# A change to a kernel

A Trainium2 kernel in raw Bass. Each change is traced through the code before it is run; then its result is given, and at the end why.

## The inputs

From the reference program:

~~~python
kernel_name = 'mk_prb_d2_jaxref_r8_60b62a'
~~~

The reference program's inputs, by name, type and shape:

~~~text
L0_attn_hidden_states: float32 [8, 512, 128]
L0_attn_wq: float32 [128, 128]
L0_attn_bq: float32 [128]
L0_attn_wk: float32 [128, 128]
L0_attn_bk: float32 [128]
L0_attn_wv: float32 [128, 128]
L0_attn_bv: float32 [128]
L0_attn_wo: float32 [128, 128]
L0_attn_bo: float32 [128]
L0_ffn_w_router: float32 [128, 8]
L0_ffn_w1: float32 [8, 128, 512]
L0_ffn_b1: float32 [8, 512]
L0_ffn_w2: float32 [8, 512, 128]
L0_ffn_b2: float32 [8, 128]
L1_attn_g1: float32 [128]
L1_attn_Wq: float32 [1024, 128]
L1_attn_Wkv: float32 [128, 128]
L1_attn_Wout: float32 [128, 1024]
L1_attn_g2: float32 [128]
L1_ffn_w_gate: int32 [384, 128]
L1_ffn_w_up: int32 [384, 128]
L1_ffn_w_down: int32 [128, 384]
~~~

## The kernel

This version passes the check below. Parts that the changes do not touch are left out, as marked.

~~~python
from contextlib import ExitStack
import concourse.bass as bass
from concourse import mybir
ALU = mybir.AluOpType
ACT = mybir.ActivationFunctionType
AX = mybir.AxisListType
F32 = mybir.dt.float32
F32R = mybir.dt.float32r
BF16 = mybir.dt.bfloat16
I32 = mybir.dt.int32
U32 = mybir.dt.uint32
P = 128
B = 8
T = 512
E = 128
NT = T // P
EPS = 1e-5
NEG = -1e30
LOWEST = -3e38
H0, D0 = 16, 8
HG = 4
G = H0 // HG
ROW_KLO, ROW_QLO, ROW_MAX = 8, 16, 24
ROW_SUMLO = 4
QSCALE0 = D0 ** -0.5
BAND = [(0, 384, 0, 128), (0, 512, 0, 0), (0, 512, 1, 0), (128, 384, 1, 0)]
BAND_T = [(0, 384, 0), (0, 512, 384), (0, 512, 896), (128, 384, 1408)]
HALF0 = 896
PV_ORDER = (1, 2, 0, 3)
NE, F0 = 8, 512
FC = F0 // P
TT = B * NT
TURN_B = 4
TURNS_B = -(-(TT + NE - 1) // TURN_B)
NS = TURNS_B * TURN_B
AT_B1, AT_W2, AT_B2, EXPERT = F0, F0 + FC, 2 * F0 + FC, 2 * F0 + FC + E
INV = 8
ROUNDER = 1.5 * 2 ** 23
PAD = TT // 2
H1, D1 = 16, 64
NP = H1 // 2
QB, PB = 3, 4
QSCALE1, NORM_EPS, ROOT_SCALE = 16.0, 1e-12, 4.0
HID = 384
HC = HID // P
DEQUANT = 1.0 / 127.0
DR, AR = 3, 2
PER_N = dict(n_full=11, n_free=11, own=6, var=1, veps=1, rstd=1, xn=1, xcopied=1, halved=8, parted=8,
# ... lines 49 to 55 stand in the diff
PER_C = dict(squared=6, d_full=24, d_free=23, a_full=35, a_free=35, own=24, var=1, veps=1, rstd=1,
             sums=6, lens=6, q_n=6, h1=3, masked=24, pv=4, g_free=2, inverted=1, fin=1, stored=16)
CREDITED = dict(d_free=1, a_free=1, g_free=1, sums=1, h1=1, r_free=1, added=1, n_free=1, parted=1, q_max=1, xcopied=1, stored=1, pv=1,
                xt_free=1, y_full=1, y_free=1, staged=2, out0=1, out1=1, out2=1, out3=1)
N_POOL, N_SETUP, N_SETUP_ALL, N_FIRST, N_LATER = 23, 17, 19, 29, 10
N_LATE = 38
N_SORT = 9
class Signal:
    def __init__(self, ctx, nc, phase, name, per):
        self.name = f"{phase}_{name}"
        self.sem = ctx.enter_context(nc.semaphore(self.name))
        self.most = 0
        self.per, self.credit, self.n = per, CREDITED.get(name, 0), 0
    def add(self, k):
        self.n += k
        self.most = max(self.most, self.n)
        return k
    def restart(self):
        self.n = 0
    def at(self, b, k):
        return b * self.per + (k + self.credit)
class Ring:
    def __init__(self, full, free, slots):
        self.full, self.free, self.slots = full, free, slots
        self.number = {}
    def fillable(self, b, what):
        n = self.number.setdefault(what, len(self.number))
        return self.free.at(b, max(n - len(self.slots) + 1, 0))
    def slot(self, what):
        return self.slots[self.number[what] % len(self.slots)]
    def filled(self, b, what):
        return self.full.at(b, self.number[what] + 1)
    def before(self, b, what):
        return self.free.at(b, self.number[what])
    def emptied(self, b, what, before=0):
        return self.free.at(b, max(self.number[what] + 1 - before, 0))
def two_layers(nc, x, wq, bq, wk, bk, wv, bv, wo, bo, w_router, w1, b1, w2, b2,
               g1, wq1_t, wkv1_t, wout1_t, g2, w_gate_t, w_up_t, w_down_t, tokens_x, slots_y, out):
    x_d = x.rearrange("b (i p) e -> p b i e", p=P)
    out_d = out.rearrange("b (i p) e -> b p i e", p=P)
    with ExitStack() as ctx:
        def sb(name, shape, dt=F32):
            return ctx.enter_context(nc.sbuf_tensor(name, shape, dt))
        def sem(name):
            return ctx.enter_context(nc.semaphore(name))
# ... lines 101 to 106 stand in the diff
        bv_all, bo_all, g2_all = sb("bv_all", [P, E]), sb("bo_all", [P, E]), sb("g2_all", [P, E])
        g1_col = sb("g1_col", [P, 1])
        router_sb = sb("router_sb", [P, NE])
        wq1_sb = sb("wq1_sb", [P, H1 * D1])
        wkv1_sb = sb("wkv1_sb", [P, 2 * D1])
        wout1_sb = sb("wout1_sb", [P, NP, E])
        wffn = sb("wffn", [P, 3, HID])
        ident = sb("ident", [P, P])
        qlo_neg, klo_neg, ones_row, sumlo_neg = (sb(n, [P, 1]) for n in ("qlo_neg", "klo_neg", "ones_row", "sumlo_neg"))
        rows4 = sb("rows4", [P, 4, HG])
        masks = sb("masks", [P, 2, T], BF16)
        rev_e = sb("rev_e", [P, NT, NE])
        pick_sum = sb("pick_sum", [P, HG, 32])
        spread = sb("spread", [P, NP, P], F32R)
        x_all = sb("x_all", [P, B, NT, E])
        xn_all = sb("xn_all", [P, TT, E])
        gate_all = sb("gate_all", [P, TT, NE])
        wgt_all = sb("wgt_all", [P, TT])
        slots, slots_now = sb("slots", [P, TT], U32), sb("slots_now", [P, NT], U32)
        tokens, tokens_now = sb("tokens", [P, NS], U32), sb("tokens_now", [P, TURN_B], U32)
        xn, xn_t = sb("xn", [P, NT, E]), sb("xn_t", [P, T])
        stats, mv = sb("stats", [P, NT, 6]), sb("mv", [P, NT, 2])
        veps, rstd = sb("veps", [P, NT]), sb("rstd", [P, NT])
        exponents = sb("exponents", [P, NT + H1])
        full, hi = sb("full", [P, T]), sb("hi", [P, T], F32R)
        k_rows, q_rows = sb("k_rows", [P, G, T], F32R), sb("q_rows", [P, G, T], F32R)
        q_max = sb("q_max", [P, 2, T], F32R)
        rows = sb("rows", [P, H0, T], F32R)
        v_aug = sb("v_aug", [P, NT, H0, 32])
        dump = sb("dump", [P, 2, T], BF16)
        mx = sb("mx", [P, HG, NT])
        m_cols = sb("m_cols", [P, NT, HG, 32])
        arena = sb("arena", [P, 16384])
        o_raw, o_t = sb("o_raw", [P, T]), sb("o_t", [P, T])
        rden = sb("rden", [P, NT, HG])
        o_n, acc = sb("o_n", [P, NT, E]), sb("acc", [P, NT, E])
# ... lines 143 to 149 left out
        experts = arena[:, 0:NE * EXPERT].rearrange("p (e n) -> p e n", e=NE)
        b_at = NE * EXPERT
        staged = arena[:, b_at:b_at + TURN_B * EXPERT].rearrange("p (u n) -> p u n", u=TURN_B)
        sort_at = b_at + EXPERT
        b_at += TURN_B * EXPERT
        hidden = arena[:, b_at:b_at + 2 * F0].rearrange("p (u c t) -> p u c t", u=2, c=FC)
        at_tile = arena[:, b_at:b_at + TT * NS].rearrange("p (t s) -> p t s", t=TT)
        x_in = arena[:, b_at + 1024:b_at + 1536].rearrange("p (u e) -> p u e", u=TURN_B)
        x_t = arena[:, b_at + 1536:b_at + 1792].rearrange("p (u t) -> p u t", u=2)
        y_out = arena[:, b_at + 1792:b_at + 2304].rearrange("p (u e) -> p u e", u=TURN_B)
# ... lines 160 to 191 left out
        ones, before, steps = sort_view(P), sort_view(P), sort_view(TT)
# ... lines 193 to 211 left out
        s_x0, s_x, s_pool, s_set, s_phase = sem("first_x_in"), sem("x_in"), sem("pool_setup"), sem("dve_setup"), sem("phase_done")
        n_first, n_later, n_pool, n_set = [0], [0], [0], [0]
        def signals(phase, per):
# ... lines 215 to 219 left out
            if phase == "R":
                s["R"] = Ring(s["r_full"], s["r_free"], [banks_a[n][:, at:at + T] for n in range(AR) for at in (0, T)])
                return s
            if phase == "N":
                s["N"] = Ring(s["n_full"], s["n_free"], banks_d[2:])
                s["k_dma"] = [s["k_dma0"], s["k_dma1"], s["k_dma2"], s["k_dma3"]]
                return s
            s["D"] = Ring(s["d_full"], s["d_free"], banks_d if phase == "C" else banks_d[:2])
            if phase != "L":
                s["A"] = Ring(s["a_full"], s["a_free"], banks_a)
            return s
        SN, SL, SA = signals("N", PER_N), signals("L", PER_L), signals("A", PER_A)
        SB, SR, SC = signals("B", PER_B), signals("R", PER_R), signals("C", PER_C)
# ... lines 233 to 244 left out
        def _(pe):
            pe.wait_ge(s_pool, N_POOL)
            def mm(out, lhs, rhs, start=True, stop=True):
                return pe.matmul(out, lhs, rhs, start=start, stop=stop, skip_group_check=True)
            def turn(slot, tile_of, n=NT):
                return [pe.transpose(slot[:, i * P:(i + 1) * P], tile_of(i), ident[:]) for i in range(n)][-1]
            pe.wait_ge(s_set, N_SETUP)
            credit(pe, SA["pv"])
            def turn_x0(b):
                N = SN["N"]
                SN["n_full"].restart()
# ... lines 256 to 258 left out
            def project(b, which, g, w):
# ... lines 260 to 262 left out
                mm(N.slot((which, g))[:], w[:, g].rearrange("p h c d -> p (h c d)"), xn_t[:]).then_inc(N.full.sem, N.full.add(1))
            def project_v(b):
                N = SN["N"]
                pe.wait_ge(N.free.sem, N.fillable(b, "v"))
                [mm(N.slot("v")[:, i * P:(i + 1) * P], xn_t[:, i * P:(i + 1) * P], wv_sb[:])
                 for i in range(NT)][-1].then_inc(N.full.sem, N.full.add(1))
            def route(b):
                N = SN["N"]
                pe.wait_ge(N.free.sem, N.fillable(b, "logits"))
                [mm(N.slot("logits")[:, i * NE:(i + 1) * NE], xn_t[:, i * P:(i + 1) * P], router_sb[:])
                 for i in range(NT)][-1].then_inc(N.full.sem, N.full.add(1))
            def score_rows(s, t, b, g, i, heads):
# ... lines 275 to 279 left out
                for h in heads:
                    pe.wait_ge(D.free.sem, D.fillable(t, ("max", g, i, h)))
                    mm(D.slot(("max", g, i, h))[:, 0:many], q_rows[:, g, i * P:(i + 1) * P],
# ... lines 283 to 288 left out
            def attend(b, last):
                s = SA
                D, A = s["D"], s["A"]
                for name in ("d_full", "a_full", "pv"):
                    s[name].restart()
                def score_cols(g, h, half):
                    pe.wait_ge(A.free.sem, A.fillable(b, ("probs", HG * g + h, half)))
                    sl = A.slot(("probs", HG * g + h, half))
                    for j in (2 * half, 2 * half + 1):
                        first, many, at = BAND_T[j]
                        at += 128 if half == 0 else -HALF0
                        ins = mm(sl[:, at:at + many], rows[:, HG * g + h, j * P:(j + 1) * P],
                                 q_max[:, g % 2, first:first + many])
                    ins.then_inc(A.full.sem, A.full.add(1))
                def values(g, js):
# ... lines 304 to 307 left out
                    for j in js:
                        first, many, at = BAND_T[j]
                        for h in range(HG):
                            ins = mm(gather[32 * h:32 * h + 32, first:first + many], v_aug[:, j, HG * g + h, :],
                                     probs[:, (HG * g + h) % 8, at:at + many],
                                     start=(j == PV_ORDER[0]), stop=(j == PV_ORDER[-1]))
                    if js[-1] == PV_ORDER[-1]:
                        ins.then_inc(s["pv"].sem, s["pv"].add(1))
# ... lines 316 to 319 left out
                for g in range(G):
# ... lines 321 to 324 left out
                    for i in range(NT):
                        for heads, half in (((0, 1), 0), ((2,), 1), ((3,), None)):
# ... lines 327 to 331 left out
                            if g and i == 0 and half == 0:
                                pe.wait_ge(s["q_max"].sem, s["q_max"].at(b, g))
                            if half is not None:
                                score_cols(g, i, half)
# ... lines 336 to 357 left out
                        turn_x0(b + 1)
                values(G - 1, PV_ORDER)
                if not last:
                    project_v(b + 1)
                turn_out(G - 1)
                pe.wait_ge(D.free.sem, D.emptied(b, ("o.T", G - 1)))
                pe.wait_ge(D.free.sem, D.fillable(b, "heads.T"))
                turn(D.slot("heads.T"), lambda i: o_n[:, i, :]).then_inc(D.full.sem, D.full.add(1))
                pe.wait_ge(D.free.sem, D.emptied(b, "heads.T"))
                pe.wait_ge(D.free.sem, D.fillable(b, "attended"))
                [mm(D.slot("attended")[:, i * P:(i + 1) * P], o_t[:, i * P:(i + 1) * P], wo_sb[:])
                 for i in range(NT)][-1].then_inc(D.full.sem, D.full.add(1))
            turn_x0(0)
            for g in range(2):
                project(0, "k", g, wk_rep)
                project(0, "q", g, wq_rep)
            for i in range(NT):
                score_rows(SL, 0, 0, 0, i, range(HG))
            route(0)
            project_v(0)
            turn_max(SL, 0, 0)
            pe.wait_ge(s_later, 16 * N_LATER)
            with pe.Fori(0, B - 1) as b:
                attend(b, last=False)
            attend(B - 1, last=True)
            phase_end(pe, 1)
            s = SB
            pe.wait_ge(s_sort_const, 2)
            pe.wait_ge(s_sort, 1)
            mm(banks_d[0][:, 0:NE * TT], before, hot_e.rearrange("p e t -> p (e t)"))
            mm(banks_d[0][:, NE * TT:2 * NE * TT], ones, hot_e.rearrange("p e t -> p (e t)")).then_inc(s_rank, 1)
            for t in range(TT):
                if t % INV == 0:
                    pe.wait_ge(s_hot, t // INV + 1)
                    pe.wait_ge(s_rows, t // INV + 1)
                ins = mm(banks_d[2][:, 0:2 * NS], at_place[:, t], parts[:, t].rearrange("p a s -> p (a s)"),
# ... lines 394 to 430 stand in the diff
                s = SR
                R = s["R"]
                if behind:
                    pe.wait_ge(SC["a_free"].sem, SC["A"].emptied(b - 1, ("probs", NP - 1, 2)))
                for name, src, ready in (("xn.T", xn, s["xn"]), ("xa.T", xa, s["xa"])):
                    pe.wait_ge(ready.sem, ready.at(b, 1))
                    pe.wait_ge(R.free.sem, R.fillable(b, name))
                    turn(R.slot(name), lambda i: src[:, i, :]).then_inc(R.full.sem, R.full.add(1))
            def project_kv(b):
                R = SR["R"]
                pe.wait_ge(R.free.sem, R.emptied(b, "xa.T"))
                pe.wait_ge(R.free.sem, R.fillable(b, "k|v"))
                sl = R.slot("k|v")
                [mm(sl[:, i * P:(i + 1) * P], xa_t[:, i * P:(i + 1) * P], wkv1_sb[:])
                 for i in range(NT)][-1].then_inc(R.full.sem, R.full.add(1))
            def q_of(n, slot):
                return [mm(slot[:, i * P:(i + 1) * P], xa_t[:, i * P:(i + 1) * P], wq1_sb[:, n * P:(n + 1) * P])
                        for i in range(NT)][-1]
            def first_q(b):
                R = SR["R"]
                for n in range(2):
                    pe.wait_ge(R.free.sem, R.fillable(b, ("q", n)))
                    q_of(n, R.slot(("q", n))).then_inc(R.full.sem, R.full.add(1))
            def turn_k(b):
                s = SR
                R = s["R"]
                pe.wait_ge(s["k_n"].sem, s["k_n"].at(b, 1))
                for a in range(2):
                    pe.wait_ge(R.free.sem, R.fillable(b, ("k.T", a)))
                    turn(R.slot(("k.T", a)),
                         lambda i: k_nat[:, a, i].rearrange("p r d -> p (r d)").bitcast(F32)).then_inc(R.full.sem, R.full.add(1))
            def attend(b, last):
                s = SC
                D, A = s["D"], s["A"]
                for name in ("d_full", "a_full", "pv"):
                    s[name].restart()
                if not last:
                    SR["r_full"].restart()
# ... lines 469 to 471 left out
                def gate_up(c):
                    pe.wait_ge(A.free.sem, A.fillable(b, ("gu", c)))
                    sl = A.slot(("gu", c))
                    [mm(sl[:, n * T:(n + 1) * T], wffn[:, n, c * P:(c + 1) * P], xn_t[:])
                     for n in range(2)][-1].then_inc(A.full.sem, A.full.add(1))
                def turn_q(n):
# ... lines 478 to 483 left out
                    [pe.transpose(sl[:, c * T + i * P:c * T + (i + 1) * P],
                                  q_nat[:, n % 2, 2 * i + c].rearrange("p a d -> p (a d)").bitcast(F32), ident[:])
                     for c in range(2) for i in range(NT)][-1].then_inc(A.full.sem, A.full.add(1))
                def stacked(out, j, q):
                    mm(out, k_stack[:, 0, j * P:(j + 1) * P], q, stop=False)
                    return mm(out, k_stack[:, 1, j * P:(j + 1) * P], q, start=False)
# ... lines 490 to 504 left out
                def values1(n):
# ... lines 506 to 508 left out
                    [mm(sl[D1 * c:D1 * c + D1, j * P:T], v1[:, j, :], p_of(n, c, j), start=(j == 0), stop=(j == NT - 1))
                     for j in range(NT) for c in range(2)][-1].then_inc(D.full.sem, D.full.add(1))
                def sums1(m):
                    if m == 0:
                        pe.wait_ge(s["g_free"].sem, s["g_free"].at(b, 0))
                    for j in range(NT):
                        for h in range(HG):
                            ins = mm(gather[32 * h:32 * h + 32, j * P:T], pick_sum[:, m, :], p_of(2 * m + h // 2, h % 2, j),
                                     start=(m == 0 and j == 0), stop=(m == NP // 2 - 1 and j == NT - 1))
                    ins.then_inc(s["pv"].sem, s["pv"].add(1))
# ... lines 519 to 541 left out
                [mm(sl[:, i * P:(i + 1) * P], h1[:, c, i * P:(i + 1) * P],
# ... lines 543 to 547 left out
                def spread_sums(n):
                    pe.wait_ge(D.free.sem, D.fillable(b, ("1/sum", n)))
                    mm(D.slot(("1/sum", n))[:], spread[:, n, :], rsum_rows).then_inc(D.full.sem, D.full.add(1))
# ... lines 551 to 554 left out
                for n in range(NP):
# ... lines 556 to 558 left out
                    ins = [mm(gather[:, i * P:(i + 1) * P], o1[:, n, i * P:(i + 1) * P], wout1_sb[:, n, :],
                              start=(n == 0 and i == 0), stop=(n == NP - 1)) for i in range(NT)][-1]
                    if n == NP - 1:
                        ins.then_inc(D.full.sem, D.full.add(1))
# ... lines 563 to 569 left out
            with pe.Fori(0, B - 1) as b:
# ... lines 571 to 573 left out
        def _(sp):
# ... lines 575 to 590 left out
            first(bv_all[:], bv.rearrange("(a e) -> a e", a=1).to_broadcast([P, E]))
            sp.wait_ge(s_set, 5)
            def pad_k(b, g):
                s = SN
                s["k_dma"][g].restart()
# ... lines 596 to 604 left out
            for t, v in ((bo_all, bo), (g2_all, g2)):
                later(t[:], v.rearrange("(a e) -> a e", a=1).to_broadcast([P, E]))
# ... lines 607 to 613 left out
            with sp.Fori(0, B - 1) as b:
# ... lines 615 to 622 left out
            for dst, src in ((experts[:, :, 0:F0], w1.rearrange("e d f -> d e f")),
                             (experts[:, :, AT_B1:AT_W2], b1.rearrange("e (f c) -> f e c", c=FC)),
                             (experts[:, :, AT_W2:AT_B2], w2.rearrange("e (f c) d -> f e (c d)", c=FC)),
                             (experts[:, :, AT_B2:EXPERT], b2.rearrange("(a e) d -> a e d", a=1).to_broadcast([P, NE, E]))):
# ... lines 627 to 629 left out
            y_rows = slots_y.rearrange("(b u p) e -> u p b e", u=TURN_B, p=P)
            with sp.Fori(1, TURNS_B) as b:
                for u in range(TURN_B):
                    sp.wait_ge(s["y_free"].sem, s["y_free"].at(b, u - 3))
                    sp.dma_start(y_rows[u][:, bass.ds(b - 1, 1)].rearrange("p o e -> p (o e)"), y_out[:, u]).then_inc(s["out"][u].sem, s["out"][u].add(16))
            for u in range(TURN_B):
                sp.wait_ge(s["y_free"].sem, s["y_free"].at(TURNS_B - 1, u + 1))
                sp.dma_start(y_rows[u, :, TURNS_B - 1], y_out[:, u]).then_inc(s["out"][u].sem, 16)
# ... lines 638 to 640 left out
            with sp.Fori(0, B) as b:
                sp.wait_ge(s["fin"].sem, s["fin"].at(b, 1))
                sp.dma_start(out_d[bass.ds(b, 1)].rearrange("o p i e -> (o p) i e"), fin).then_inc(s["stored"].sem, s["stored"].add(16))
            sp.wait_ge(s["stored"].sem, 16 * B + 1)
        @block.gpsimd
        def _(pool):
            def step(ins):
                ins.then_inc(s_pool, 1)
# ... lines 649 to 660 left out
            step(pool.memset(ident[:], 0.0))
            keep(ident[:], ALU.not_equal, 1.0, 0, [[-1, P]], 1)
# ... lines 663 to 677 left out
            def x_root(b):
                for name in ("veps", "rstd", "xcopied"):
                    SN[name].restart()
                root(SN, 1, b)
            def keep_x(b):
                s = SN
                pool.wait_ge(s["xn"].sem, s["xn"].at(b, 1))
                pool.tensor_copy(xn_all[:, bass.ds(b * NT, NT), :], xn[:]).then_inc(s["xcopied"].sem, s["xcopied"].add(1))
            def attend(b, last):
                s = SA
                s["masked"].restart()
                for h in range(H0):
                    for half in range(2):
                        pool.wait_ge(s["A"].free.sem, s["A"].emptied(b, ("probs", h, half)))
                        apart(pool)
                        at = 256 if half == 0 else HALF0
                        v = arena[:, (h % 8) * 2 * HALF0 + at:(h % 8) * 2 * HALF0 + at + 1024] \
                            .rearrange("p (j t) -> p j t", j=2)[:, :, 0:P]
                        pool.affine_select(
                            out=v, in_=v, compare_op=ALU.is_ge, fill=0.0, base=0,
                            pattern=[[0, 2], [-1 if half == 0 else 1, P]], channel_multiplier=1 if half == 0 else -1).then_inc(s["masked"].sem, s["masked"].add(1))
# ... lines 699 to 705 left out
            def late(ins):
                ins.then_inc(s_late, 1)
# ... lines 708 to 716 left out
            with pool.Fori(0, B - 1) as b:
# ... lines 718 to 721 left out
            for ins in (
# ... lines 723 to 737 left out
                ins().then_inc(s_sort_const, 1)
# ... lines 739 to 752 left out
            def fetch_inputs(u):
                pool.indirect_dma_start(x_in[:, u, :], None, tokens_x, bass.IndirectOffsetOnAxis(
# ... lines 755 to 757 left out
            fetch_tokens(tokens[:, 0:TURN_B])
            pool.wait_ge(SB["turn"].sem, SB["turn"].at(0, 1))
            for u in range(TURN_B):
                fetch_inputs(u)
            SB["turn"].restart()
            with pool.Fori(1, TURNS_B) as b:
                for u in range(TURN_B):
                    pool.wait_ge(SB["in"][u].sem, SB["in"][u].at(b, 0))
                apart(pool)
                fetch_tokens(tokens[:, bass.ds(b * TURN_B, TURN_B)])
                for u in range(TURN_B):
                    pool.wait_ge(SB["turn"].sem, SB["turn"].at(b, 1))
                    pool.wait_ge(SB["xt_full"].sem, SB["xt_full"].at(b, u - 3))
                    apart(pool)
                    fetch_inputs(u)
            for u in range(TURN_B):
                SB["in"][u].add(16)
            for u in range(TURN_B):
                pool.wait_ge(SB["out"][u].sem, SB["out"][u].at(TURNS_B, 0))
            phase_end(pool, 2)
            def fetch_slots(b):
                s = SR
                s["picked"].restart()
                s["back"].restart()
                pool.wait_ge(s["added"].sem, s["added"].at(b, 0))
                apart(pool)
                pool.tensor_copy(slots_now[:], slots[:, bass.ds(b * NT, NT)]).then_inc(s["picked"].sem, s["picked"].add(1))
            def fetch(b, tiles_of):
# ... lines 786 to 788 left out
                for i in tiles_of:
                    pool.indirect_dma_start(y_back[:, i, :], None, slots_y, bass.IndirectOffsetOnAxis(
# ... lines 791 to 799 left out
            def attend(b, last):
                s = SC
                for name in ("veps", "rstd", "lens", "masked"):
                    s[name].restart()
                for name in () if last else ("veps", "rstd", "lens"):
                    SR[name].restart()
                for n in range(NP):
# ... lines 807 to 809 left out
                    for third, spans in enumerate((((0, 512),), ((896, 512),), ((1792, 256), (2304, 128)))):
                        pool.wait_ge(s["A"].free.sem, s["A"].emptied(b, ("probs", n, third)))
                        apart(pool)
                        for lo, gap in spans:
                            v = arena[:, at + lo:at + lo + 2 * gap].rearrange("p (j t) -> p j t", j=2)[:, :, 0:P]
                            ins = pool.affine_select(out=v, in_=v, compare_op=ALU.is_ge, fill=0.0, base=0,
                                                     pattern=[[0, 2], [1, P]], channel_multiplier=-1)
                        ins.then_inc(s["masked"].sem, s["masked"].add(1))
# ... lines 818 to 835 left out
            with pool.Fori(0, B - 1) as b:
# ... lines 837 to 839 left out
        def _(act):
# ... lines 841 to 849 left out
            def x_turned0(b):
                N = SN["N"]
                SN["halved"].restart()
# ... lines 853 to 864 left out
            def expl(b):
                s = SN
                s["lge"].restart()
                act.wait_ge(s["lg"].sem, s["lg"].at(b, 1))
                act.activation(lge[:], lg[:], ACT.Exp).then_inc(s["lge"].sem, s["lge"].add(1))
            def attend(b, last):
                s = SA
                A = s["A"]
                s["a_free"].restart()
                s["g_free"].restart()
                def out_rows(g):
# ... lines 876 to 878 left out
                    act.activation(o_raw[:], gather[:], ACT.Copy).then_inc(s["g_free"].sem, s["g_free"].add(1))
                for g in range(G):
                    ahead = g + 2 < G or not last
                    b_ahead = b + (g + 2) // G
                    for i in range(HG):
                        h = HG * g + i
                        for half in range(2):
                            act.wait_ge(A.full.sem, A.filled(b, ("probs", h, half)))
                            sl = A.slot(("probs", h, half))
                            if half == 0:
                                act.wait_ge(s["pv"].sem, s["pv"].at(b, max(g - 1, 0)))
                            act.activation(probs[:, h % 8, half * HALF0:(half + 1) * HALF0],
                                           sl[:, 128:1024] if half == 0 else sl[:, 0:HALF0], ACT.Exp).then_inc(A.free.sem, A.free.add(1))
                        if i == 0 and ahead:
                            halve(b_ahead, "k", (g + 2) % G, bk_col, 1.0)
                        if g > 1 and i == 0:
                            out_rows(g - 2)
                        if g + 1 == G and i == 2:
                            out_rows(g - 1)
                        if i == 2 and ahead:
                            halve(b_ahead, "q", (g + 2) % G, bq_col, QSCALE0)
                    if g == 1 and not last:
                        x_turned0(b + 1)
                if not last:
                    expl(b + 1)
                out_rows(G - 1)
            x_turned0(0)
            for g in range(2):
                halve(0, "k", g, bk_col, 1.0)
                halve(0, "q", g, bq_col, QSCALE0)
            expl(0)
            with act.Fori(0, B - 1) as b:
                attend(b, last=False)
            attend(B - 1, last=True)
            phase_end(act, 1)
            s = SB
            for t in range(0, TT, INV):
                act.wait_ge(s_tiled, t // INV + 1)
# ... lines 917 to 926 stand in the diff
            credit(act, SC["a_free"])
            def move_x(b):
                s = SR
                s["moved"].restart()
                act.wait_ge(s["r_full"].sem, s["R"].filled(b, "xn.T"))
                act.activation(xn_t[:], s["R"].slot("xn.T"), ACT.Copy).then_inc(s["moved"].sem, s["moved"].add(1))
            def move_kv(b):
                s = SR
                act.wait_ge(s["r_full"].sem, s["R"].filled(b, "k|v"))
                kv = tiles(s["R"].slot("k|v"))
                act.activation(v1, kv[:, :, D1:2 * D1], ACT.Copy)
                act.activation(kf, kv[:, :, 0:D1], ACT.Copy)
                act.activation(kn, kv[:, :, 0:D1], ACT.Square).then_inc(s["moved"].sem, s["moved"].add(1))
            def move_k(b):
                s = SR
                for a in range(2):
                    act.wait_ge(s["r_full"].sem, s["R"].filled(b, ("k.T", a)))
                    act.activation(k_stack[:, a, :], s["R"].slot(("k.T", a)), ACT.Copy).then_inc(s["moved"].sem, s["moved"].add(1))
            def first_squares(b):
                s = SR
                s["squared"].restart()
                for n in range(2):
                    act.wait_ge(s["r_full"].sem, s["R"].filled(b, ("q", n)))
                    if n:
                        act.wait_ge(s["sums"].sem, s["sums"].at(b, 2))
                    act.activation(q_sq.rearrange("p g d -> p (g d)"), s["R"].slot(("q", n)),
                                   ACT.Square).then_inc(s["squared"].sem, s["squared"].add(1))
            def attend(b, last):
                s = SC
                D, A = s["D"], s["A"]
                s["a_free"].restart()
                s["squared"].restart()
                def squares(n):
                    act.wait_ge(D.full.sem, D.filled(b, ("q", n)))
                    if n == 2:
                        act.wait_ge(SR["sums"].sem, SR["sums"].at(b, 3))
# ... lines 963 to 1002 left out
            with act.Fori(0, B - 1) as b:
# ... lines 1004 to 1006 left out
        def _(dve):
            def setup(ins):
                ins.then_inc(s_set, 1)
# ... lines 1010 to 1014 left out
            def row_stats(s, src, b):
                for i in range(NT):
                    ins = dve.bn_stats(stats[:, i, :], src(i))
                ins.then_inc(s["own"].sem, s["own"].add(1))
                dve.wait_ge(s["own"].sem, s["own"].at(b, s["own"].n))
                apart(dve)
                for i in range(NT):
                    ins = dve.bn_aggr(mv[:, i, :], stats[:, i, :])
                ins.then_inc(s["var"].sem, s["var"].add(1))
            def row_apply(s, k, src, dst, b):
                dve.wait_ge(s["rstd"].sem, s["rstd"].at(b, k))
                dve.wait_ge(s["var"].sem, s["var"].at(b, k))
                for i in range(NT):
                    ins = dve.tensor_scalar(dst[:, i, :], src(i), mv[:, i, 0:1], rstd[:, i:i + 1], ALU.subtract, ALU.mult)
                return ins
            credit(dve, SA["d_free"], SL["d_free"], SN["parted"])
            def x_of(b):
                return x_all[:, bass.ds(b, 1)].rearrange("p o i e -> p (o i) e")
            def x_stats(b):
                for name in ("own", "var"):
                    SN[name].restart()
                row_stats(SN, lambda i: x_of(b)[:, i, :], b)
            def normalise_x(b):
                s = SN
                for name in ("xn", "parted", "lg", "gate"):
                    s[name].restart()
# ... lines 1041 to 1053 left out
            def gate(b):
# ... lines 1055 to 1060 left out
                ins = dve.tensor_tensor(lg[:], lv, lmx[:].unsqueeze(2).to_broadcast([P, NT, NE]), ALU.subtract)
                ins.then_inc(N.free.sem, 1)
# ... lines 1063 to 1074 left out
                dve.tensor_tensor(gate_all[:, bass.ds(b * NT, NT)], hot[:],
# ... lines 1076 to 1101 left out
            def attend(b, last):
                s = SA
                D, A = s["D"], s["A"]
                for name in ("d_free", "own", "mcol", "q_max"):
                    s[name].restart()
# ... lines 1107 to 1151 left out
                ins = dve.tensor_tensor(acc[:], tiles(D.slot("attended")), bo_all[:].unsqueeze(1).to_broadcast([P, NT, E]), ALU.add)
                ins.then_inc(D.free.sem, D.free.add(1))
# ... lines 1154 to 1192 left out
            with dve.Fori(0, B - 1) as b:
# ... lines 1194 to 1199 left out
            def sorted_step(ins):
                ins.then_inc(s_sort, 1)
# ... lines 1202 to 1204 left out
            rank = banks_d[0][:, 0:NE * TT].rearrange("p (e t) -> p e t", e=NE)
            total = banks_d[0][:, NE * TT:2 * NE * TT].rearrange("p (e t) -> p e t", e=NE)
# ... lines 1207 to 1235 left out
            sorted_step(dve.tensor_scalar(tile_half, slot_f, -(P - 1) / 2, 1.0 / P, ALU.add, ALU.mult))
            dve.wait_ge(s_sort, n_sort[0])
            sorted_step(dve.tensor_scalar(tile_big, tile_half, ROUNDER, None, ALU.add))
            dve.wait_ge(s_sort, n_sort[0])
            sorted_step(dve.tensor_scalar(tile_f, tile_big, -ROUNDER, None, ALU.add))
            dve.wait_ge(s_sort, n_sort[0])
            sorted_step(dve.scalar_tensor_tensor(out=place, in0=tile_f, scalar=-float(P), in1=slot_f, op0=ALU.mult, op1=ALU.add))
            dve.wait_ge(s_sort, n_sort[0])
            for t in range(0, TT, INV):
                some = slice(t, t + INV)
                dve.tensor_tensor(at_tile[:, some], tile_no[:, 0:NS, 0].unsqueeze(1).to_broadcast([P, INV, NS]),
                                  tile_f[:, some].unsqueeze(2).to_broadcast([P, INV, NS]), ALU.is_equal).then_inc(s_tiled, 1)
                sorted_step(dve.tensor_tensor(at_place[:, some], column_no.unsqueeze(1).to_broadcast([P, INV, P]),
                                              place[:, some].unsqueeze(2).to_broadcast([P, INV, P]), ALU.is_equal))
                dve.wait_ge(s_tiled, t // INV + 1)
                dve.wait_ge(s_sort, n_sort[0])
                dve.tensor_tensor(tile_steps[:, some], at_tile[:, some], steps[:, some].unsqueeze(2).to_broadcast([P, INV, NS]),
                                  ALU.mult).then_inc(s_hot, 1)
            sorted_step(dve.tensor_tensor(end_e, base_e, many_tiles, ALU.add))
            dve.wait_ge(s_sort, n_sort[0])
            sorted_step(dve.tensor_tensor(tile_past, tile_no, end_e.unsqueeze(1).to_broadcast([P, NS + 2, NE]), ALU.is_ge))
            dve.wait_ge(s_sort, n_sort[0])
            sorted_step(dve.reduce_sum(expert_f, tile_past, AX.X))
            dve.wait_ge(s_sort, n_sort[0])
            sorted_step(dve.tensor_scalar(tile_expert, expert_f, float(NE - 1), None, ALU.min))
            dve.wait_ge(s_sort, n_sort[0])
            def stage(tile, u):
                e = dve.value_load(tile_expert[0:1, tile], min_val=0, max_val=NE - 1)
                return dve.tensor_copy(staged[:, u], experts[:, bass.ds(e, 1)].rearrange("p o n -> p (o n)"))
            dve.wait_ge(s_inverse, 1)
            sorted_step(dve.tensor_copy(token_f, banks_d[2][:, NS:2 * NS]))
            dve.wait_ge(s_sort, n_sort[0])
            sorted_step(dve.tensor_tensor(token_f, banks_d[2][:, 0:NS], token_f, ALU.add))
            dve.wait_ge(s_sort, n_sort[0])
            dve.tensor_copy(tokens[:], token_f).then_inc(s_tokens, 1)
            dve.wait_ge(s_w12, 64)
# ... lines 1272 to 1301 stand in the diff
                dve.wait_ge(s["lens"].sem, s["lens"].at(b, k))
                dve.tensor_scalar(length, length, scale, NORM_EPS, ALU.mult, ALU.max).then_inc(s["own"].sem, s["own"].add(1))
                dve.wait_ge(s["own"].sem, s["own"].at(b, s["own"].n))
                dve.reciprocal(dst, length).then_inc(s["own"].sem, s["own"].add(1))
                dve.wait_ge(s["own"].sem, s["own"].at(b, s["own"].n))
            def add_experts(b):
                s = SR
                dve.wait_ge(s["back"].sem, s["back"].at(b, 16 * NT))
                dve.tensor_tensor(y_back, y_back, wgt_all[:, bass.ds(b * NT, NT)].unsqueeze(2).to_broadcast([P, NT, E]),
                                  ALU.mult).then_inc(s["own"].sem, s["own"].add(1))
                dve.wait_ge(s["own"].sem, s["own"].at(b, s["own"].n))
                dve.tensor_tensor(x_of(b), x_of(b), y_back, ALU.add).then_inc(s["added"].sem, s["added"].add(1))
                dve.wait_ge(s["added"].sem, s["added"].at(b, 1))
            def x_turned(b):
                R = SR["R"]
                dve.wait_ge(SR["moved"].sem, SR["moved"].at(b, 1))
                dve.sem_inc(R.free.sem, R.free.add(1))
                dve.wait_ge(R.full.sem, R.filled(b, "xa.T"))
                dve.tensor_scalar(xa_t[:], R.slot("xa.T"), g1_col[:, 0:1], None, ALU.mult).then_inc(R.free.sem, R.free.add(1))
            def kv_out(b):
                s = SR
                R = s["R"]
                dve.wait_ge(s["moved"].sem, s["moved"].at(b, 2))
                dve.sem_inc(R.free.sem, R.free.add(1))
                dve.reduce_sum(ksum[:], kn, AX.X).then_inc(s["sums"].sem, s["sums"].add(1))
            def k_unit(b):
                s = SR
                inverse(s, klen[:], ksum[:], 1, b, 1.0)
                dve.scalar_tensor_tensor(out=kn, in0=kf, scalar=ROOT_SCALE, in1=ksum[:].unsqueeze(2).to_broadcast([P, NT, D1]),
                                         op0=ALU.mult, op1=ALU.mult).then_inc(s["own"].sem, s["own"].add(1))
                dve.wait_ge(s["own"].sem, s["own"].at(b, s["own"].n))
                twice = kn.unsqueeze(2).to_broadcast([P, NT, 2, D1])
                dve.tensor_copy(k_nat[:, 0], twice).then_inc(s["own"].sem, s["own"].add(1))
                dve.wait_ge(s["own"].sem, s["own"].at(b, s["own"].n))
                dve.tensor_tensor(k_nat[:, 1], twice, k_nat[:, 0].bitcast(F32), ALU.subtract).then_inc(s["k_n"].sem, s["k_n"].add(1))
            def q_sums(s, k, b):
# ... lines 1338 to 1359 left out
            def attend(b, last):
                s = SC
                D, A = s["D"], s["A"]
                for name in ("d_free", "own", "var", "sums", "q_n", "h1", "g_free", "inverted", "fin"):
                    s[name].restart()
                for name in () if last else ("r_free", "own", "var", "xn", "xa", "sums", "q_n", "k_n", "added"):
                    SR[name].restart()
# ... lines 1367 to 1397 left out
                if not last:
                    x_turned(b + 1)
                dve.wait_ge(s["pv"].sem, s["pv"].at(b, NP // 2))
                dve.reciprocal(rsum, gather[:]).then_inc(s["g_free"].sem, s["g_free"].add(1))
# ... lines 1402 to 1424 left out
                row_stats(s, lambda i: gather[:, i * P:(i + 1) * P], b)
                row_apply(s, 1, lambda i: gather[:, i * P:(i + 1) * P], y1, b).then_inc(s["g_free"].sem, s["g_free"].add(1))
                dve.wait_ge(s["g_free"].sem, s["g_free"].at(b, 2))
                dve.tensor_tensor(y1, y1, g2_all[:].unsqueeze(1).to_broadcast([P, NT, E]), ALU.mult).then_inc(s["own"].sem, s["own"].add(1))
# ... lines 1429 to 1438 left out
            x_turned(0)
# ... lines 1440 to 1446 left out
            with dve.Fori(0, B - 1) as b:
# ... lines 1448 to 1455 left out
def kernel(**inputs):
# ... lines 1457 to 1475 left out
    args.append(nc.dram_tensor("tokens_x", (TT * P, E), F32, kind="Internal").ap())
    args.append(nc.dram_tensor("slots_y", (NS * P, E), F32, kind="Internal").ap())
    args.append(nc.dram_tensor("out_0", (B, T, E), F32, kind="ExternalOutput").ap())
# ... lines 1479 to 1481 left out
~~~

## The check

Each version is built for the chip and then run in the instruction-level simulator with its race detector on. The run must end, and the outputs must be finite and agree with the reference within bounds. A version can fail by a data race, a semaphore race, a deadlock, NaN or inf, wrong values, a read of memory that it has not written, or a refusal by the build. The simulator fills memory that was never written with NaN and refuses most reads of bytes that still belong to an earlier tile. The race detector takes semaphore waits and drains, with what follows from them, as order. Queue order serves between TensorE's matmuls and transposes, except in the row-tile case below; on another engine it does not order a compute instruction's write after an earlier compute instruction's read, whatever the distance. It also counts as data races, when nothing orders them, two engines on one PSUM bank and 32-partition quadrant, reads included; two matmuls from different row tiles of one tiling mode into one bank and quadrant; and two Pool instructions in which different Q7 cores both read or both write the same 16 partitions, the cores being counted from each operand's start partition. A wait on an engine's compute instruction covers its earlier compute instructions. Most reads of SBUF or PSUM bytes last written under another tensor's name are refused, padding included.

## Change 1, to the kernel above

~~~diff
--- before.py
+++ after.py
@@ -49,7 +49,7 @@
              k_dma0=16 * HG, k_dma1=16 * HG, k_dma2=16 * HG, k_dma3=16 * HG, lg=1, lge=1, gate=1)
 PER_L = dict(d_full=17, d_free=17, own=1, mcol=1)
 PER_A = dict(d_full=74, d_free=74, a_full=32, a_free=32, own=9, mcol=G, q_max=G, masked=32, pv=G, g_free=G)
-PER_B = dict(xt_full=4, xt_free=4, staged=4, h_full=4, h_free=4, y_full=4, y_free=4,
+PER_B = dict(xt_full=4, xt_free=4, staged=4, h_full=4 * 2, h_free=4, y_full=4, y_free=4,
              turn=1, in0=16, in1=16, in2=16, in3=16, out0=16, out1=16, out2=16, out3=16)
 PER_R = dict(r_full=7, r_free=7, own=13, var=2, veps=2, rstd=2, xn=1, xa=1, squared=2, sums=3, lens=3, q_n=2, k_n=1, moved=4,
              picked=1, back=16 * NT, added=1)
@@ -101,6 +101,11 @@
         banks_d = [ctx.enter_context(nc.psum_tensor(f"ring_d{n}", [P, T], F32)) for n in range(DR)]
         gather = ctx.enter_context(nc.psum_tensor("gather", [P, T], F32))
         banks_a = [ctx.enter_context(nc.psum_tensor(f"ring_a{n}", [P, 2 * T], F32)) for n in range(AR)]
+        def hidden_bank(u, c):
+            half, at = divmod(c, FC // 2)
+            return banks_a[u % 2][:, half * T + at * P:half * T + (at + 1) * P]
+        def y_bank(u):
+            return (banks_d[2], gather)[u % 2][:, 0:E]
         wq_rep, wk_rep = sb("wq_rep", [P, G, HG, 4, D0]), sb("wk_rep", [P, G, HG, 4, D0])
         wv_sb, wo_sb = sb("wv_sb", [P, E]), sb("wo_sb", [P, E])
         bq_col, bk_col, bk_in = sb("bq_col", [P, G]), sb("bk_col", [P, G]), sb("bk_in", [P, G])
@@ -394,37 +399,45 @@
                          start=(t == 0), stop=(t == TT - 1))
             ins.then_inc(s_inverse, 1)
             credit(pe, s["y_full"])
-            with pe.Fori(0, TURNS_B) as b:
-                def x_turned(u):
-                    pe.wait_ge(s["in"][u].sem, s["in"][u].at(b, 16))
-                    pe.wait_ge(s["xt_free"].sem, s["xt_free"].at(b, max(u - 1, 0)))
-                    pe.transpose(banks_d[u % 2][:, 0:P], x_in[:, u], ident[:]).then_inc(s["xt_full"].sem, s["xt_full"].add(1))
-                def up(u):
-                    pe.wait_ge(s["xt_free"].sem, s["xt_free"].at(b, u + 1))
-                    pe.wait_ge(s["staged"].sem, s["staged"].at(b, u - 1))
-                    for c in range(FC):
-                        ins = mm(banks_a[u % 2][:, c * P:(c + 1) * P],
-                                 staged[:, u, 0:F0].rearrange("p (f c) -> p c f", c=FC)[:, c], x_t[:, u % 2])
-                    ins.then_inc(s["h_full"].sem, s["h_full"].add(1))
-                def down(u):
-                    pe.wait_ge(s["h_free"].sem, s["h_free"].at(b, u + 1))
-                    pe.wait_ge(s["y_free"].sem, s["y_free"].at(b, max(u - 1, 0)))
-                    for c in range(FC):
-                        ins = mm(banks_a[u % 2][:, T:T + E], hidden[:, u % 2, c],
-                                 staged[:, u, AT_W2 + c * E:AT_W2 + (c + 1) * E], start=(c == 0), stop=(c == FC - 1))
-                    ins.then_inc(s["y_full"].sem, s["y_full"].add(1))
-                x_turned(0)
-                x_turned(1)
-                up(0)
-                up(1)
-                x_turned(2)
-                x_turned(3)
-                down(0)
-                down(1)
-                up(2)
-                up(3)
-                down(2)
-                down(3)
+            def x_turned(b, u):
+                pe.wait_ge(s["in"][u].sem, s["in"][u].at(b, 16))
+                pe.wait_ge(s["xt_free"].sem, s["xt_free"].at(b, max(u - 1, 0)))
+                pe.transpose(banks_d[u % 2][:, 0:P], x_in[:, u], ident[:]).then_inc(s["xt_full"].sem, s["xt_full"].add(1))
+            def up(b, u):
+                pe.wait_ge(s["xt_free"].sem, s["xt_free"].at(b, u + 1))
+                pe.wait_ge(s["staged"].sem, s["staged"].at(b, u - 1))
+                for c in range(FC):
+                    ins = mm(hidden_bank(u, c), staged[:, u, 0:F0].rearrange("p (f c) -> p c f", c=FC)[:, c], x_t[:, u % 2])
+                    if (c + 1) % (FC // 2) == 0:
+                        ins.then_inc(s["h_full"].sem, s["h_full"].add(1))
+            def down(b, u):
+                pe.wait_ge(s["h_free"].sem, s["h_free"].at(b, u + 1))
+                pe.wait_ge(s["y_free"].sem, s["y_free"].at(b, max(u - 1, 0)))
+                for c in range(FC):
+                    ins = mm(y_bank(u), hidden[:, u % 2, c],
+                             staged[:, u, AT_W2 + c * E:AT_W2 + (c + 1) * E], start=(c == 0), stop=(c == FC - 1))
+                ins.then_inc(s["y_full"].sem, s["y_full"].add(1))
+            def run_experts(b, last):
+                for name in ("xt_full", "h_full", "y_full"):
+                    s[name].restart()
+                up(b, 0)
+                up(b, 1)
+                x_turned(b, 2)
+                x_turned(b, 3)
+                down(b, 0)
+                down(b, 1)
+                up(b, 2)
+                up(b, 3)
+                if not last:
+                    x_turned(b + 1, 0)
+                    x_turned(b + 1, 1)
+                down(b, 2)
+                down(b, 3)
+            x_turned(0, 0)
+            x_turned(0, 1)
+            with pe.Fori(0, TURNS_B - 1) as b:
+                run_experts(b, last=False)
+            run_experts(TURNS_B - 1, last=True)
             phase_end(pe, 2)
             credit(pe, SC["pv"])
             def turn_x(b, behind=True):
@@ -917,10 +930,11 @@
                 act.activation(tile_rows[:, t:t + INV], at_tile[:, t:t + INV], ACT.Copy, scale=token_no[:, 0:1]).then_inc(s_rows, 1)
             with act.Fori(0, TURNS_B) as b:
                 for u in range(TURN_B):
-                    act.wait_ge(s["h_full"].sem, s["h_full"].at(b, u + 1))
                     act.wait_ge(s["y_full"].sem, s["y_full"].at(b, max(u - 2 + 1, 0)))
                     for c in range(FC):
-                        ins = act.activation(hidden[:, u % 2, c], banks_a[u % 2][:, c * P:(c + 1) * P], ACT.Relu,
+                        if c % (FC // 2) == 0:
+                            act.wait_ge(s["h_full"].sem, s["h_full"].at(b, 2 * u + c // (FC // 2) + 1))
+                        ins = act.activation(hidden[:, u % 2, c], hidden_bank(u, c), ACT.Relu,
                                              bias=staged[:, u, AT_B1 + c:AT_B1 + c + 1])
                     ins.then_inc(s["h_free"].sem, s["h_free"].add(1))
             phase_end(act, 2)
@@ -1272,30 +1286,38 @@
             for u in range(2):
                 stage(slice(u, u + 1), u).then_inc(s["staged"].sem, 1)
             credit(dve, s["xt_free"], s["y_free"])
-            with dve.Fori(0, TURNS_B) as b:
-                def x_copied(u):
-                    dve.wait_ge(s["xt_full"].sem, s["xt_full"].at(b, u + 1))
-                    dve.tensor_copy(x_t[:, u % 2], banks_d[u % 2][:, 0:P]).then_inc(s["xt_free"].sem, s["xt_free"].add(1))
-                def stage_ahead(u):
-                    dve.wait_ge(s["y_free"].sem, s["y_free"].at(b, u - u % 2))
-                    stage(bass.ds(b * TURN_B + (u + 2), 1), (u + 2) % TURN_B).then_inc(s["staged"].sem, s["staged"].add(1))
-                def y_stored(u):
-                    dve.wait_ge(s["y_full"].sem, s["y_full"].at(b, u + 1))
-                    dve.wait_ge(s["out"][u].sem, s["out"][u].at(b, 0))
-                    dve.tensor_tensor(y_out[:, u], banks_a[u % 2][:, T:T + E], staged[:, u, AT_B2:EXPERT], ALU.add) \
-                        .then_inc(s["y_free"].sem, s["y_free"].add(1))
-                x_copied(0)
-                x_copied(1)
-                stage_ahead(0)
-                stage_ahead(1)
-                x_copied(2)
-                x_copied(3)
-                y_stored(0)
-                y_stored(1)
-                stage_ahead(2)
-                stage_ahead(3)
-                y_stored(2)
-                y_stored(3)
+            def x_copied(b, u):
+                dve.wait_ge(s["xt_full"].sem, s["xt_full"].at(b, u + 1))
+                dve.tensor_copy(x_t[:, u % 2], banks_d[u % 2][:, 0:P]).then_inc(s["xt_free"].sem, s["xt_free"].add(1))
+            def stage_ahead(b, u):
+                dve.wait_ge(s["y_free"].sem, s["y_free"].at(b, u - u % 2))
+                stage(bass.ds(b * TURN_B + (u + 2), 1), (u + 2) % TURN_B).then_inc(s["staged"].sem, s["staged"].add(1))
+            def y_stored(b, u):
+                dve.wait_ge(s["y_full"].sem, s["y_full"].at(b, u + 1))
+                dve.wait_ge(s["out"][u].sem, s["out"][u].at(b, 0))
+                dve.tensor_tensor(y_out[:, u], y_bank(u), staged[:, u, AT_B2:EXPERT], ALU.add) \
+                    .then_inc(s["y_free"].sem, s["y_free"].add(1))
+            def run_experts(b, last):
+                for name in ("xt_free", "staged", "y_free"):
+                    s[name].restart()
+                stage_ahead(b, 0)
+                stage_ahead(b, 1)
+                x_copied(b, 2)
+                x_copied(b, 3)
+                y_stored(b, 0)
+                y_stored(b, 1)
+                stage_ahead(b, 2)
+                stage_ahead(b, 3)
+                if not last:
+                    x_copied(b + 1, 0)
+                    x_copied(b + 1, 1)
+                y_stored(b, 2)
+                y_stored(b, 3)
+            x_copied(0, 0)
+            x_copied(0, 1)
+            with dve.Fori(0, TURNS_B - 1) as b:
+                run_experts(b, last=False)
+            run_experts(TURNS_B - 1, last=True)
             phase_end(dve, 2)
             credit(dve, SC["d_free"], SC["g_free"], SC["sums"], SC["h1"], SR["added"], SR["r_free"], SR["sums"])
             def inverse(s, length, dst, k, b, scale):
~~~

### Trace

1. Hunks, in order.
- `PER_B`: `h_full` goes from 4 to 8 per turn.
- Two helpers. `hidden_bank(u, c)` puts chunks 0,1 in columns 0:256 of `banks_a[u % 2]` and chunks 2,3 in columns 512:768. `y_bank(u)` is `banks_d[2]` or `gather`, columns 0:128.
- PE: the loop becomes a prologue (`x_turned` 0 and 1 of turn 0), `Fori(0, TURNS_B - 1)` and an unrolled last turn. The next turn's two transposes sit between `up(b, 3)` and `down(b, 2)`. `h_full` rises twice per `up`.
- ACT: the `y_full` wait comes first, and the `h_full` wait comes at c = 0 and c = 2.
- DVE: the same rotation, with the next turn's `x_copied` before `y_stored(b, 2)`. `y_stored` reads `y_bank(u)`.

2. Constants and geometry. TT = 32, NE = 8, so TURNS_B = ceil(39/4) = 10 and NS = 40. The loop runs b = 0..8 and the tail is b = 9. Each `banks_a[n]` is 1024 fp32, two banks of 512. For c = 3, `divmod(3, 2)` gives (1, 1), columns 640:768. Each matmul stays in one bank. The Trainium skill's PSUM page says two engines must not touch one bank and quadrant together, which is the rule the split must meet.

3. `h_full`. PE increments when `(c + 1) % 2 == 0`, at c = 1 and c = 3. ACT waits for `at(b, 2 * u + c // 2 + 1)`, credit 0. Turn 0, u = 0: 1 then 2; u = 3: 7 then 8. Turn 4, u = 2: 32+5 = 37 and 38. Turn 9, u = 3: 79 and 80. PE has then made exactly that many increments. ACT reads columns 0:256 while PE may write 512:768: different banks.

4. Does PE overwrite a hidden bank still being read? `up(b, 2)` follows `down(b, 0)`, which waited for `h_free.at(b, 1)` = 4b+1, ACT's last activation of u = 0. `up(b, 3)` follows `down(b, 1)` likewise. `up(b+1, 0)` and `up(b+1, 1)` follow `down(b, 2)` and `down(b, 3)`, with waits 4b+3 and 4b+4. Every reuse has its wait earlier on PE. Each chunk is one matmul with `start=True`, so a cleared bit in the shared bank costs no partial sum.

5. `hidden` reuse. ACT waits for `y_full.at(b, max(u - 1, 0))` with credit 1. For u = 2 that is 4b+2, so `down(b, 0)` has ended; for u = 3, `down(b, 1)`; for u = 0 and 1, all downs of earlier turns. The swapped order of the two waits cannot block: PE issues `down(b, 0)` before `up(b, 2)`. The bias in `staged` is ordered through `h_full`, since `up` waited for `staged` before its first matmul.

6. The y banks. `down(b, u)` waits for `y_free.at(b, max(u - 1, 0))`, credit 1. For u = 2, 4b+2 means `y_stored(b, 0)` ended, the last reader of `banks_d[2]`; for u = 3, 4b+3 covers `gather`. For u = 0 and 1, 4b+1 covers the previous turn. `y_stored` waits for `y_full` 4b+u+2, exactly after its down. The accumulation over c has its bank alone, as no other matmul in the loop targets it.

7. Are those banks free when the loop begins? `banks_d[2]` held the inverse; DVE reads it in the two `token_f` steps, and each is followed by `dve.wait_ge(s_sort, n_sort[0])` before `credit(dve, s["xt_free"], s["y_free"])`. `down(0, 0)` needs that credit. `gather` was last used in the first phase, where PE's `phase_end(pe, 1)` stands between. The body of `phase_end` is left out, but PE's own `turn_out(G - 1)` consumes what ACT copied from `gather`. On leaving, phase C gets `d_free` and `g_free` from DVE after `phase_end(dve, 2)`, and DVE is the last reader of both banks.

8. The rotated transposes. `x_turned(b+1, 0)` waits for `xt_free.at(b+1, 0)` = 4b+5, which is credit 1 plus all four copies through `x_copied(b, 3)`, so `banks_d[0]` and `banks_d[1]` are both read out. `x_turned(b+1, 1)` waits for the same value. `x_copied(b+1, 0)` waits for 4(b+1)+1 transposes. Counting the prologue's 2 and four per trip, the transpose of turn b+1, u = 0 is number 4b+5: equal.

9. Could the early `x_copied(b+1, 0)` clobber `x_t[:, 0]` while `up(b, 2)` reads it? The transpose is queued after `up(b, 2)` and `up(b, 3)`, and the tensor engine page states that MATMULs complete in program order, so its `xt_full` increment covers both. The write after `x_copied(b, 2)` is ordered through the `xt_free` wait of that transpose. No race here.

10. Does `up` still see its own x? `up(b, u)` waits for 4b+u+2 on `xt_free`. For b = 1, u = 0 that is 6: credit, four copies of turn 0, and `x_copied(1, 0)`. It is met before the trip starts. For b = 9, u = 3 it is 41, the total 1+40.

11. Staging. `stage_ahead(b, 0)` fills slot 2 for tile 4b+2 after `y_free` 4b+1, so `y_stored(b-1, 3)` ended. Its order against the two early copies changed, but the wait stands. `stage_ahead(b, 2)` waits for 4b+3, both first stores. `up(b, u)` wants 4b+u+1 stagings; `up(b+1, 0)` wants 4b+5, which is 2 plus `stage_ahead(b, 0..2)`. Last tile index is 36+5 = 41, inside the NS + 2 = 42 columns of `tile_past`. At b = 0, DVE's order of copies and first stagings equals the old one, so sort scratch under slots 2 and 3 sees no earlier overwrite.

12. Cycle search. PE before `down(b, 2)` now needs `in[0]` at 16(b+1)+16. Pool fetches that after `xt_full.at(b+1, -3)` = 4b+1, the transpose of (b, 0), and after turn b's fetches landed; neither waits on a down of turn b. DVE before `y_stored(b, 2)` needs only those transposes, whose `xt_free` need is `x_copied(b, 3)`, earlier on DVE. `down(b, 3)` needs `y_stored(b, 1)`, earlier on DVE too. `y_stored` needs SP's store of the previous turn, which needs its `y_free` 4b+u-2 only. No cycle.

13. Trace counters. `restart()` precedes each body. `most` reaches `xt_full` 4, `h_full` 8, `xt_free` 4, `staged` 4, `y_full` and `y_free` 4, matching `PER_B`. The hidden consistency check cannot be quoted. More `value_load` sites on DVE (10 instead of 6) use registers whose number the Trainium skill does not say.

14. Weighing. No fault was found. The riskiest new access is `x_copied(b+1, 0)` over `x_t[:, 0]`, closed by the `xt_full` wait behind `up(b, 3)`; next is DVE and PE on `gather`, closed by `y_free`. The remaining doubt is unseen builder checks. The forecast is a pass.

Verdict before the run: it passes the check (chance of passing: 90 in 100).

### Result

The version passed the check.

## Why change 1 passed

A near version failed with a data race:

~~~text
PsumBankConflict: PSUM bank conflict (core 0): Activation READ(ring_a0) and the earlier PE WRITE(ring_a0) both use PSUM bank 4, partitions 0-31, and nothing orders them: the earlier instruction is PE instruction #2056 and engine Activation is only synchronized with PE instructions through #2053.
Prior Instruction I-1246 :  PE Matmult out=[dt.float32@ring_a0_set+384:[[1024, 128], [1, 128]]] in=[dt.float32@arena_set+15408:[[16384, 128], [1, 128]], dt.float32@arena_set+9251:[[16384, 128], [4, 128]]] start_tensor_calc=True stop_tensor_calc=True tile_size=(128, 128) tile_position=(0, 0)  update:S[B_h_full]++1
[cut]
~~~

From that version to this one (the hunks that bear on the fault; one other is left out):

~~~diff
--- before.py
+++ after.py
@@ -50,5 +50,5 @@
 PER_L = dict(d_full=17, d_free=17, own=1, mcol=1)
 PER_A = dict(d_full=74, d_free=74, a_full=32, a_free=32, own=9, mcol=G, q_max=G, masked=32, pv=G, g_free=G)
-PER_B = dict(xt_full=4, xt_free=4, staged=4, h_full=4 * FC, h_free=4, y_full=4, y_free=4,
+PER_B = dict(xt_full=4, xt_free=4, staged=4, h_full=4 * 2, h_free=4, y_full=4, y_free=4,
              turn=1, in0=16, in1=16, in2=16, in3=16, out0=16, out1=16, out2=16, out3=16)
 PER_R = dict(r_full=7, r_free=7, own=13, var=2, veps=2, rstd=2, xn=1, xa=1, squared=2, sums=3, lens=3, q_n=2, k_n=1, moved=4,
@@ -102,4 +102,9 @@
         gather = ctx.enter_context(nc.psum_tensor("gather", [P, T], F32))
         banks_a = [ctx.enter_context(nc.psum_tensor(f"ring_a{n}", [P, 2 * T], F32)) for n in range(AR)]
+        def hidden_bank(u, c):
+            half, at = divmod(c, FC // 2)
+            return banks_a[u % 2][:, half * T + at * P:half * T + (at + 1) * P]
+        def y_bank(u):
+            return (banks_d[2], gather)[u % 2][:, 0:E]
         wq_rep, wk_rep = sb("wq_rep", [P, G, HG, 4, D0]), sb("wk_rep", [P, G, HG, 4, D0])
         wv_sb, wo_sb = sb("wv_sb", [P, E]), sb("wo_sb", [P, E])
@@ -403,11 +408,12 @@
                 pe.wait_ge(s["staged"].sem, s["staged"].at(b, u - 1))
                 for c in range(FC):
-                    mm(banks_a[u % 2][:, c * P:(c + 1) * P], staged[:, u, 0:F0].rearrange("p (f c) -> p c f", c=FC)[:, c],
-                       x_t[:, u % 2]).then_inc(s["h_full"].sem, s["h_full"].add(1))
+                    ins = mm(hidden_bank(u, c), staged[:, u, 0:F0].rearrange("p (f c) -> p c f", c=FC)[:, c], x_t[:, u % 2])
+                    if (c + 1) % (FC // 2) == 0:
+                        ins.then_inc(s["h_full"].sem, s["h_full"].add(1))
             def down(b, u):
                 pe.wait_ge(s["h_free"].sem, s["h_free"].at(b, u + 1))
                 pe.wait_ge(s["y_free"].sem, s["y_free"].at(b, max(u - 1, 0)))
                 for c in range(FC):
-                    ins = mm(banks_a[u % 2][:, T:T + E], hidden[:, u % 2, c],
+                    ins = mm(y_bank(u), hidden[:, u % 2, c],
                              staged[:, u, AT_W2 + c * E:AT_W2 + (c + 1) * E], start=(c == 0), stop=(c == FC - 1))
                 ins.then_inc(s["y_full"].sem, s["y_full"].add(1))
@@ -927,6 +933,7 @@
                     act.wait_ge(s["y_full"].sem, s["y_full"].at(b, max(u - 2 + 1, 0)))
                     for c in range(FC):
-                        act.wait_ge(s["h_full"].sem, s["h_full"].at(b, FC * u + c + 1))
-                        ins = act.activation(hidden[:, u % 2, c], banks_a[u % 2][:, c * P:(c + 1) * P], ACT.Relu,
+                        if c % (FC // 2) == 0:
+                            act.wait_ge(s["h_full"].sem, s["h_full"].at(b, 2 * u + c // (FC // 2) + 1))
+                        ins = act.activation(hidden[:, u % 2, c], hidden_bank(u, c), ACT.Relu,
                                              bias=staged[:, u, AT_B1 + c:AT_B1 + c + 1])
                     ins.then_inc(s["h_free"].sem, s["h_free"].add(1))
~~~

The easiest place to break is a ReLU that reads finished hidden chunks while PE still writes later ones. `hidden_bank` keeps it right: `half * T + at * P` puts chunks 0 and 1 in one 2 KiB bank and chunks 2 and 3 in the next. `h_full` rises only at `(c + 1) % (FC // 2) == 0`, and ACT waits at `2 * u + c // (FC // 2) + 1`. Whatever PE still writes is then in another bank.

The near version raised `h_full` after every chunk, with all four in columns 0:512 of one bank. Its message shows PE #2056 writing `ring_a0_set+384`, which is 3·128. Its stationary operand at 9251 is 8·1156 + 3, so this is chunk 3 of slot 0. ACT was ordered only through #2053, likely chunk 0 (the ACT instruction is cut off). Disjoint columns did not help.

The deciding rule is on the skill's PSUM page and in the message: two engines may not use one bank and quadrant unordered. The kernel before the change was safe because `h_full` rose once, after all four chunks. With hidden data now in both banks of the pair, `down` writes to `y_bank`, so that `y_stored` on DVE does not read a bank that a later `up` writes.

On a chip. No chip run of this version is shown, and a pass in the simulator leaves that open.

The trace in hindsight. Steps 2 and 3 decided it: the bank rule, then the `h_full` counts (37 and 38, 79 and 80) with "different banks".

Two false steps. Step 10 says of the wait for 6 "It is met before the trip starts". PE's last wait in trip 0, in `down(0, 3)`, is `y_free` 3, that is `y_stored(0, 1)`, which precedes `x_copied(1, 0)` on DVE. PE can reach trip 1 with only 5 guaranteed; the `xt_free` wait itself orders the read. Step 11 says of `stage_ahead(b, 0)` "Its order against the two early copies changed". It did not: before and after the change, `x_copied(b, 0)` and `x_copied(b, 1)` precede it on DVE and `x_copied(b + 1, 0)` follows it; only `y_stored(b - 1, 2)` and `y_stored(b - 1, 3)` moved, to after those two copies.

Step 7 rested on the unprinted bodies of `phase_end` and `turn_out`, and step 13 on an unseen check. The pass settles for the simulator the `gather` handover and the 10 `value_load` sites.

To carry over. When a semaphore is split so that one engine starts on part of a PSUM result, check that the chunks still being written lie in another bank (or quadrant) than the chunks released; disjoint columns are not enough.
